# A change to a kernel

A Trainium2 kernel in Tile. Each change is traced through the code before it is run; then its result is given, and at the end why.

## The inputs

From the reference program:

~~~python
kernel_name = 'mk_conv_preact_d2_conv_nchw512_769f76'
~~~

The reference program's inputs, by name, type and shape:

~~~text
x: float32 [2, 512, 64, 64]
L0_conv_dw_w: float32 [512, 1, 3, 3]
L0_conv_dw_b: float32 [512]
L0_conv_ln_g: float32 [512]
L0_conv_ln_b: float32 [512]
L0_conv_off_w: float32 [512, 288]
L0_conv_off_b: float32 [288]
L0_conv_mask_w: float32 [512, 144]
L0_conv_mask_b: float32 [144]
L0_conv_in_w: float32 [512, 512]
L0_conv_in_b: float32 [512]
L0_conv_out_w: float32 [512, 512]
L0_conv_out_b: float32 [512]
L1_conv_Wq: float32 [64, 512]
L1_conv_Wk: float32 [64, 512]
L1_conv_Wv: float32 [512, 512]
L1_conv_align_w: float32 [64]
L1_conv_Wfc: float32 [512, 512]
L1_conv_bfc: float32 [512]
L1_conv_gamma: float32 [512]
L1_conv_beta: float32 [512]
~~~

## The kernel

This version passes the check below. Parts that the changes do not touch are left out, as marked.

~~~python
from collections import deque
from contextlib import ExitStack
from itertools import zip_longest
import concourse.bass as bass
import concourse.tile as tile
from concourse import mybir
from concourse.masks import make_identity
from concourse._compat import with_exitstack
F32 = mybir.dt.float32
I32 = mybir.dt.int32
AF = mybir.ActivationFunctionType
ALU = mybir.AluOpType
AX = mybir.AxisListType
PSUM = bass.MemoryType.PSUM
DRAM = bass.MemoryType.DRAM
P = 128
NB = 2
C = 512
KB = C // P
H = W = 64
S = H * W
# ... lines 22 to 24 left out
G = 16
# ... lines 26 to 29 left out
NCH = S // CH
ROWS = CH // W
# ... lines 32 to 35 left out
DQ = 64
# ... lines 37 to 39 left out
def general_path(ctx: ExitStack, tc: tile.TileContext, t_in: dict, out: bass.AP):
# ... lines 41 to 44 left out
    dram = ctx.enter_context(tc.tile_pool(name="dram", bufs=1, space=DRAM))
# ... lines 46 to 52 left out
    def load_w(name, cols, pool):
# ... lines 54 to 78 left out
    with ExitStack() as l0:
        wp = l0.enter_context(tc.tile_pool(name="l0w", bufs=1))
        big = l0.enter_context(tc.tile_pool(name="l0big", bufs=4))
        cv = l0.enter_context(tc.tile_pool(name="l0conv", bufs=2))
        gp = l0.enter_context(tc.tile_pool(name="l0gather", bufs=4))
        sm = l0.enter_context(tc.tile_pool(name="l0small", bufs=2))
# ... lines 85 to 105 left out
        ones = wp.tile([P, P], F32, name="ones_c")
        nc.vector.memset(ones, 1.0 / C)
        def build_table(n):
            for kb in range(KB):
                raw = []
# ... lines 111 to 237 left out
        def step(queue):
            while queue:
                try:
                    next(queue[0])
                    return
                except StopIteration:
                    queue.popleft()
# ... lines 245 to 305 left out
    with ExitStack() as l1:
        xc = l1.enter_context(tc.tile_pool(name="xc", bufs=10))
        bnp = l1.enter_context(tc.tile_pool(name="bnp", bufs=1))
        gamma = load("L1_conv_gamma", [P, KB], None, bnp)
        beta = load("L1_conv_beta", [P, KB], None, bnp)
        bst = bnp.tile([P, KB, NB * NCH, 6], F32, name="bst")
        last = []
        with ExitStack() as at:
            aw = at.enter_context(tc.tile_pool(name="l1w", bufs=1))
            kv = at.enter_context(tc.tile_pool(name="l1kv", bufs=1))
            wk2 = at.enter_context(tc.tile_pool(name="l1work", bufs=2))
            ps = at.enter_context(tc.tile_pool(name="l1ps", bufs=2, space=PSUM))
            wq = load_w("wqT", DQ, aw)
            wk = load_w("wkT", DQ, aw)
            wfc = load_w("wfcT", C, aw)
            al = load("L1_conv_align_w", [DQ, 1], None, aw)
            bfc = load("L1_conv_bfc", [P, KB], None, aw)
            ones = aw.tile([P, P], F32, name="ones_k")
            nc.vector.memset(ones, 1.0)
            nmz = aw.tile([P, 4, DQ + 1], F32, name="nmz")
            nc.vector.memset(nmz, 0.0)
            wv = xc.tile([P, KB, C], F32, tag="xc", name="wv")
            nc.sync.dma_start(wv, t_in["L1_conv_Wv"].rearrange("(kb p) m -> p kb m", p=P))
            wc = aw.tile([P, KB, C], F32, name="wc")
            for cb in range(KB):
                pw = ps.tile([P, C], F32, tag="mm", name="pw")
                for kb in range(KB):
                    nc.tensor.matmul(
                        pw, wv[:, kb, cb * P : (cb + 1) * P], wfc[:, kb, :],
                        start=(kb == 0), stop=(kb == KB - 1),
                    )
                nc.scalar.copy(wc[:, cb, :], pw)
            for n in range(NB):
# ... lines 339 to 346 left out
                for ch in range(NCH):
# ... lines 348 to 354 left out
                    xs.append(xt)
                    pk = ps.tile([P, CH], F32, tag="mm", name="pk")
                    for kb in range(KB):
                        nc.tensor.matmul(
                            pk[:DQ, :], wk[:, kb, :], xt[:, kb, :], start=(kb == 0), stop=(kb == KB - 1)
                        )
                    nc.scalar.activation(kT[:DQ, ch * CH : (ch + 1) * CH], pk[:DQ, :], AF.Tanh)
                    for sub in range(4):
                        pv = ps.tile([P, C], F32, tag="av", bufs=4, name="pv")
                        for kb in range(KB):
                            nc.tensor.matmul(
                                pv, xt[:, kb, sub * P : (sub + 1) * P], wc[:, kb, :],
# ... lines 367 to 369 left out
                def queries(qb):
# ... lines 371 to 378 left out
                    mx = wk2.tile([P, 4, NCH], F32, name="mx")
                    for qi in range(4):
                        for j in range(NCH):
# ... lines 382 to 391 left out
                    nc.scalar.copy(q[DQ : DQ + 1, :], pn[DQ : DQ + 1, :])
                    return q
                q = queries(0)
                for qb in range(NCH):
                    qn = queries(qb + 1) if qb + 1 < NCH else None
                    av = [ps.tile([P, CH], F32, tag="av", bufs=4, name=f"av{cb}") for cb in range(KB)]
                    tot = wk2.tile([P, CH], F32, name="tot", bufs=1)
                    def probs(kt):
# ... lines 400 to 403 left out
                        if kt == 0:
                            nc.vector.tensor_copy(tot, e)
                        else:
                            nc.vector.tensor_add(tot, tot, e)
# ... lines 408 to 418 left out
                    nc.tensor.matmul(pr, ones, tot, start=True, stop=True)
# ... lines 420 to 422 left out
                    for cb in range(KB):
# ... lines 424 to 430 left out
                        nc.vector.scalar_tensor_tensor(
                            ct[:, cb, :], pf, bfc[:, cb : cb + 1], ct[:, cb, :], ALU.add, ALU.add
                        )
                        nc.vector.bn_stats(bst[:, cb, n * NCH + qb, :], ct[:, cb, :])
                    if n + 1 < NB:
                        nc.sync.dma_start(c0_d[qb], ct)
                    else:
                        last.append(ct)
                    q = qn
        fin = l1.enter_context(tc.tile_pool(name="fin", bufs=4))
# ... lines 441 to 450 left out
        for n in reversed(range(NB)):
            for ch in range(NCH):
                xr = fin.tile([P, KB, CH], F32, name="xr")
                nc.sync.dma_start(xr, x1_d[n][ch])
                if n + 1 < NB:
                    ct = fin.tile([P, KB, CH], F32, name="cr")
                    nc.scalar.dma_start(ct, c0_d[ch])
                else:
                    ct = last[ch]
# ... lines 460 to 467 left out
PR, PC = 4, 8
# ... lines 469 to 472 left out
NW = 25
NSEQ = NB * NCH
SUM_MAX = 1e20
NG = S // P // 4
SLOTS = 7 * (NG + 1)
LEAD = 4
SCORE_MAX = 6.0
@with_exitstack
def kernel_body(ctx: ExitStack, tc: tile.TileContext, t_in: dict, out: bass.AP):
    nc = tc.nc
    keep = ctx.enter_context(tc.tile_pool(name="keep", bufs=1))
    far = keep.tile([P, NSEQ], F32, name="far")
    sums = keep.tile([P, 2, 4 * G], F32, name="sums")
    nc.vector.memset(sums, 0.0)
    al = keep.tile([DQ, 2], F32, name="al_f")
    nc.gpsimd.dma_start(al[:, 0:1], t_in["L1_conv_align_w"])
    nc.vector.tensor_reduce(al[:, 1:2], al[:, 0:1], AX.X, ALU.max, apply_absolute_value=True)
    nc.vector.memset(al[:, 0:1], 1.0 / SCORE_MAX)
    window_path(tc, t_in, out, far, sums)
    with tc.tile_pool(name="flag", bufs=1) as fp, tc.tile_pool(name="flagps", bufs=1, space=PSUM) as fps:
# ... lines 493 to 498 left out
        nc.vector.tensor_reduce(sm1, sums, AX.XY, ALU.max)
# ... lines 500 to 512 left out
    with tc.If(again > 0):
        general_path(tc, t_in, out)
@with_exitstack
def window_path(ctx: ExitStack, tc: tile.TileContext, t_in: dict, out: bass.AP, far: bass.AP, sums: bass.AP):
    nc = tc.nc
    x_v = t_in["x"].rearrange("n (cb p) h w -> n p cb (h w)", p=P)
    out_v = out.rearrange("n (cb p) h w -> n p cb (h w)", p=P)
    const = ctx.enter_context(tc.tile_pool(name="wconst", bufs=1))
    dram = ctx.enter_context(tc.tile_pool(name="wdram", bufs=1, space=DRAM))
    x1_d = [dram.tile([NCH, P, KB, CH], F32, name=f"wx1_{n}") for n in range(NB)]
# ... lines 523 to 530 stand in the diff
        return t
    def load_w(name, cols, pool, **kw):
        return load(name, [P, KB, cols], t_in[name].rearrange("(kb p) m -> p kb m", p=P), pool, **kw)
    gmat = load("gmat", [P, P])
    ident = const.tile([P, P], F32, name="ident")
    make_identity(nc, ident)
    eps = const.tile([P, 1], F32, name="eps")
    nc.vector.memset(eps, EPS)
    stats2 = [const.tile([P, KB, NCH, 6], F32, name=f"stats2_{n}") for n in range(NB)]
# ... lines 540 to 565 left out
    def group_norm(mv, k, small, psum):
        result = []
        for _ in group_norm_steps(mv, k, small, psum, result):
            pass
        return result
    with ExitStack() as l0:
        wp = l0.enter_context(tc.tile_pool(name="w0w", bufs=1))
        io = l0.enter_context(tc.tile_pool(name="w0io", bufs=1))
        cv = l0.enter_context(tc.tile_pool(name="w0conv", bufs=1))
        sm = l0.enter_context(tc.tile_pool(name="w0small", bufs=1))
        ps = l0.enter_context(tc.tile_pool(name="w0ps", bufs=4, space=PSUM))
        xt_d = [dram.tile([WIN, WIN, C], F32, name=f"xt_{n}") for n in range(NB)]
# ... lines 578 to 589 left out
        nc.sync.dma_start(in_w, t_in["L0_conv_in_w"].rearrange("(kb p) m -> p kb m", p=P))
        in_b = load("L0_conv_in_b", [P, KB], t_in["L0_conv_in_b"].rearrange("(kb p) -> p kb", p=P), wp)
# ... lines 592 to 598 left out
        nc.sync.dma_start(om_w0, t_in["om_w"].rearrange("(kb p) m -> p kb m", p=P))
        om_b0 = cv.tile([P, 3 * GP], F32, tag="dT", name="om_b_sb", bufs=2)
        nc.sync.dma_start(om_b0, t_in["om_b"].partition_broadcast(P))
# ... lines 602 to 604 left out
        out_w = load_w("L0_conv_out_w", C, wp)
        out_b = load("L0_conv_out_b", [P, KB], None, wp)
        wv = cv.tile([P, KB, C], F32, tag="dT", name="wv", bufs=2)
        nc.sync.dma_start(wv, t_in["L1_conv_Wv"].rearrange("(kb p) m -> p kb m", p=P))
        wf = [io.tile([P, C], F32, tag="res", name="wf", bufs=4) for _ in range(KB)]
        for kb in range(KB):
            nc.sync.dma_start(wf[kb], t_in["wfcT"][kb * P : (kb + 1) * P, :])
        ones = wp.tile([P, P], F32, name="ones_c")
        nc.vector.memset(ones, 1.0 / C)
# ... lines 614 to 623 left out
        edge = io.tile([P, ROWS + 2, W], F32, name="raw", bufs=3).rearrange("p r c -> p (r c)")[:, :C]
        nc.sync.dma_start(edge, t_in["L0_conv_in_b"].partition_broadcast(P))
        nc.vector.tensor_scalar(edge, edge, -1.0, None, ALU.mult)
        def border():
            for n in range(NB):
# ... lines 629 to 632 left out
        def image_stats(n):
            mv = sm.tile([P, KB, 2], F32, name="gn_mv")
            room = [early[:, 0], early[:, 1], io.tile([P, CH], F32, name="xraw")] if n else []
            pieces, ahead = deque((kb, h) for kb in range(KB) for h in range(NCH)), deque()
            def refill():
                while len(ahead) < 3 and pieces:
                    k2, h2 = pieces.popleft()
                    ahead.append(room[len(pieces) % 3])
# ... lines 641 to 644 left out
            for kb in range(KB):
                st = sm.tile([P, NCH, 6], F32, name="gn_st")
                for h in range(NCH):
                    if n == 0:
                        t = img[kb][:, h * CH : (h + 1) * CH]
                    else:
                        refill()
                        t = ahead.popleft()
# ... lines 653 to 662 left out
        def project(i):
            n, ch = divmod(i, NCH)
# ... lines 665 to 667 left out
            raws = deque()
            def read(kb):
                if i < 3:
                    raws.append(img[kb][:, lo * W : hi * W].rearrange("p (r c) -> p r c", c=W))
                else:
                    t = io.tile([P, ROWS + 2, W], F32, name="raw", bufs=3)
                    nc.sync.dma_start(t[:, : hi - lo, :].rearrange("p r c -> p (r c)"), x_v[n, :, kb, lo * W : hi * W])
                    raws.append(t[:, : hi - lo, :])
# ... lines 676 to 680 left out
            if ch == NCH - 1:
                nc.gpsimd.memset(xn[:, :, ROWS + 1, :], 0.0)
            for kb in range(KB):
                nc.scalar.activation(
                    xn[:, kb, r0 : r0 + hi - lo, :], raws.popleft(),
# ... lines 686 to 690 left out
            for t in range(ROWS // 2):
# ... lines 692 to 699 left out
                nc.scalar.copy(xj, pq)
# ... lines 701 to 704 left out
        def features(i):
# ... lines 706 to 716 left out
            for kb in range(KB):
                for tap in (0, 2, 3, 4, 5, 6, 7, 8):
                    dst, src, wt = tap_of(kb, tap)
                    nc.vector.scalar_tensor_tensor(dst, src, wt, dst, ALU.mult, ALU.add)
                    if tap < 8:
                        yield
                if kb == 1:
                    if i == 1:
                        tot = io.tile([P, ROWS + 2, W], F32, name="raw", bufs=3).rearrange("p r c -> p (r c)")[:, :CH]
                    else:
                        tot = sm.tile([P, CH], F32, tag="tot", name="tot")
                    nc.gpsimd.tensor_add(tot, a[:, 0, :], a[:, 1, :])
                elif kb > 1:
                    nc.gpsimd.tensor_add(tot, tot, a[:, kb, :])
                yield
            def mean_over_c(tot):
                p = ps.tile([P, CH], F32, tag="mm", name="p_mean")
                nc.tensor.matmul(p, ones, tot, start=True, stop=True)
                return p
            mu = mean_over_c(tot)
            yield
            nc.vector.tensor_sub(a, a, mu.unsqueeze(1).to_broadcast([P, KB, CH]))
            f = cv.tile([P, KB, CH], F32, tag="feat", name="feat")
            for kb in range(KB):
                nc.scalar.activation(f[:, kb, :], a[:, kb, :], AF.Square)
                if kb == 1:
                    sq = sm.tile([P, CH], F32, tag="tot", name="sq")
# ... lines 744 to 748 left out
            rstd = sm.tile([P, CH], F32, tag="tot", name="rstd")
# ... lines 750 to 762 left out
        def weights(i):
# ... lines 764 to 817 left out
            at = sm.tile([P, G, 4, 32], F32, tag="tx", name="at")
# ... lines 819 to 829 left out
        def fetch(i, s):
            if i >= NSEQ:
                return
            n, ch = divmod(i, NCH)
            t = io.tile([P, PX, C], F32, name="patch", bufs=2)
            for p in range(PX):
                nc.sync.dma_start(
                    t[:SN, p, :], xt_d[n][ch * ROWS + PR * s : ch * ROWS + PR * s + SY, PC * p : PC * p + SX, :]
                )
            patches[i, s] = t
        def sample(i):
            n, ch = divmod(i, NCH)
            at = [awT[32 * t : 32 * t + NW].rearrange("w g (c s r p) -> w c r g s p", c=2, s=2, r=PR) for t in range(4)]
            for d0 in range(0, PR * PC, 4):
# ... lines 844 to 850 left out
                copy = nc.vector.tensor_copy if i == NSEQ - 1 and d0 % PC else nc.scalar.copy
# ... lines 852 to 858 left out
            for s in range(2):
                xp = patches.pop((i, s))
                for cb in range(KB):
# ... lines 862 to 867 left out
                    for q in range(4):
# ... lines 869 to 872 left out
                        copy = nc.vector.tensor_copy if i == NSEQ - 1 and q % 2 else nc.scalar.copy
# ... lines 874 to 904 left out
        def period(y, v, m, w, f, g, p, more, last):
# ... lines 906 to 942 left out
            for k, steps in enumerate((1, 2, 2, 2)):
                p()
                w(steps)
                if k == 0:
                    if last:
# ... lines 948 to 952 left out
                if k < 3 and (k or not last):
# ... lines 954 to 959 left out
        def next_to_last(y, v, m, w):
# ... lines 961 to 967 left out
            for _ in range(4):
# ... lines 969 to 977 left out
        def last_period(y, v, m, _):
# ... lines 979 to 981 left out
            for steps in (2, 2, 2, 1):
                m(2)
                y(steps)
                next(norm, None)
            for _ in range(8):
                m()
                next(norm, None)
            for _ in norm:
                pass
        def value_weights():
            for cb in range(KB):
                pw = ps.tile([P, C], F32, tag="mm", name="pw")
                for kb in range(KB):
                    nc.tensor.matmul(
                        pw, wv[:, kb, cb * P : (cb + 1) * P], wf[kb], start=(kb == 0), stop=(kb == KB - 1)
                    )
                t = io.tile([P, C], F32, tag="xj", name="wc_part", bufs=2)
                nc.scalar.copy(t, pw)
# ... lines 1000 to 1012 left out
        later, y, f = image_stats(1), Chain(sample, NSEQ), Chain(features, 2)
        def more():
            next(later, None)
        with tc.manual_schedule():
            p0, p1, p2 = [Chain(project, i) for i in range(3)]
            f0, f1, v, products = Chain(features, 0), Chain(features, 1), Chain(weights, 0), value_weights()
# ... lines 1019 to 1029 left out
            next(products)
            p1()
            f1(2)
            next(products)
# ... lines 1034 to 1046 left out
            next(products)
# ... lines 1048 to 1054 left out
            fetch(0, 0)
            fetch(0, 1)
# ... lines 1057 to 1072 left out
            next(products)
            run(output_bias())
            v()
            for i in range(NSEQ):
                if i == NCH - 3:
                    run(later)
                    for k, name in enumerate(("wkT", "wqT", "wkT")):
                        nc.sync.dma_start(wkq[:, :, k, :], t_in[name].rearrange("(kb p) m -> p kb m", p=P))
                    for h in range(2):
                        nc.sync.dma_start(al[h * DQ : (h + 1) * DQ, :], t_in["L1_conv_align_w"])
                w, m, g = Chain(weights, i + 1), Chain(sample, i), Chain(features, i + 3)
# ... lines 1084 to 1090 left out
    with ExitStack() as l1, tc.manual_schedule():
        HC = C // 2
        HQ = CH // 2
        ring = l1.enter_context(tc.tile_pool(name="w1ring", bufs=38, reuse_waits="tile"))
        bnp = l1.enter_context(tc.tile_pool(name="w1bnp", bufs=1))
        bst = bnp.tile([P, KB, NB * NCH, 6], F32, name="bst")
# ... lines 1097 to 1099 left out
        def piece(name, shape=(P, 2, CH)):
            return ring.tile(list(shape), F32, tag="r", name=name)
        kept = {}
        waiting = deque((n, qb, h) for n in reversed(range(NB)) for qb in range(NCH) for h in range(2))
        ready = deque()
        def fetch(new):
            n, qb, h = waiting.popleft()
            xr = new("xr")
            nc.sync.dma_start(xr, x1_d[n][qb][:, 2 * h : 2 * h + 2, :])
            ct = None
            if n + 1 < NB or qb < NCH - 2:
                ct = new("cr")
                nc.sync.dma_start(ct, c_d[n][qb][:, 2 * h : 2 * h + 2, :])
            ready.append((n, qb, h, ct, xr))
        with ExitStack() as inner:
            wk = inner.enter_context(tc.tile_pool(name="w1work", bufs=1))
            ps = inner.enter_context(tc.tile_pool(name="w1ps", bufs=1, space=PSUM))
            def bank(name):
                return ps.tile([P, 4, HQ], F32, tag="A", name=name, bufs=3)
# ... lines 1119 to 1121 left out
                def tile(self, shape, dtype, tag, name):
                    return pair_bank(name)[:, 0, :]
            ones = bnp.tile([P, P], F32, name="ones_k")
            nc.vector.memset(ones, 1.0)
            def normalize(t, k0, sc, bi):
                for r in range(2):
                    k = k0 + r
                    nc.scalar.activation(
                        t[:, r, :], t[:, r, :], AF.Identity, bias=bi[:, k : k + 1], scale=sc[:, k : k + 1]
                    )
            def load_chunk(n, ch, queue, name="xt"):
                halves = [piece(name) for _ in range(2)]
# ... lines 1134 to 1136 left out
            def load_pixels(n, i, queue):
                return [load_chunk(n, 2 * i + h, queue) for h in range(2)]
            def sum_pixels(engine, pair):
                (a_lo, a_hi), (b_lo, b_hi) = pair
                s = [piece("xs") for _ in range(4)]
                engine.tensor_add(s[0], b_lo, b_hi)
                engine.tensor_sub(s[1], s[0], a_lo)
                engine.tensor_sub(s[2], a_lo, b_lo)
                engine.tensor_sub(s[3], a_hi, s[1])
                return s
            def value_output():
                t = [piece("wc") for _ in range(2)]
# ... lines 1149 to 1151 left out
            def sum_value_output(wc):
                b = [x.rearrange("p r (l c) -> p l r c", l=2) for x in wc]
                t = [piece("wcs", (P, 2, 2, HC)) for _ in range(2)]
                nc.vector.tensor_sub(t[0][:, 0], b[0][:, 1], b[0][:, 0])
                nc.vector.tensor_sub(t[0][:, 1], b[1][:, 1], t[0][:, 0])
# ... lines 1157 to 1191 stand in the diff
                for h in range(2):
                    nc.sync.dma_start(q[h * DQ : (h + 1) * DQ], q_d[n][k])
                return q
            class Chunk:
                def __init__(self, n, k):
                    self.n, self.k = n, k
# ... lines 1198 to 1203 stand in the diff
            def transform(t):
                x = blocks(t)
                nc.vector.tensor_sub(x[:, 1], x[:, 1], x[:, 0])
            def produce(c, key, g):
                h, qh = ROW[key]
                i, u = divmod(g, 2)
                p = pair_bank("pS")
                for a in range(2):
                    r = slice(a * DQ, (a + 1) * DQ)
                    nc.tensor.matmul(
                        p[:, a, :], keys[r, i, (2 * u + h) * P : (2 * u + h + 1) * P], c.q[r, qh, :], start=True, stop=True
                    )
                e = piece("e")
# ... lines 1217 to 1227 stand in the diff
                nc.vector.tensor_add(t1, t1, c.e["e3", g])
                if g < NG:
                    add_total(c, 1, t1)
            def settle(c, key, g):
                e = c.e[key, g]
                transform(e)
                if key in ("e0", "e2"):
                    add_total(c, 0, e)
# ... lines 1236 to 1247 stand in the diff
                for h in range(2):
                    c.e[f"e{2 * h + qh}", NG] = x[h]
            def norm_residual(c, qh):
                for h in range(2):
                    normalize(c.e[f"e{2 * h + qh}", NG], 2 * h, *norms[c.n])
            def scale_residual(c, qh):
                for h in range(2):
                    t = c.e[f"e{2 * h + qh}", NG]
                    nc.vector.tensor_mul(t, t, rin[:, qh, :].unsqueeze(1).to_broadcast([P, 2, CH]))
                    transform(t)
                if qh:
                    second_row(c, NG)
            def inner_sums(c, p, g):
                x = blocks(c.e[ORDER[p][0], g])
                t = wk.tile([P, 3, HQ], F32, name="tt", bufs=LEAD + 1)
                nc.vector.tensor_sub(t[:, 0], x[:, 1], x[:, 3])
# ... lines 1264 to 1270 stand in the diff
            def products(c, p, g, v, t):
                if g == 0:
                    c.acc = bank("accx"), bank("accy")
                ax, ay = c.acc
                x = blocks(c.e[ORDER[p][0], g])
                for out, blk, op, first, final in (
# ... lines 1277 to 1280 left out
                ):
                    nc.tensor.matmul(out, v[:, blk, :], op, start=(first and g == 0), stop=(final and g == NG))
            def first_copy(c):
                ax, ay = c.acc
                u = wk.tile([P, HQ], F32, name="u")
                nc.scalar.copy(u, ax[:, 0])
                return u
            def finish(c, t, ch, qh):
                nc.vector.tensor_mul(t, t, rin[:, qh, :].unsqueeze(1).to_broadcast([P, 2, CH]))
                for r in range(2):
                    cb = 2 * ch + r
                    nc.scalar.activation(t[:, r, :], t[:, r, :], AF.Identity, bias=bfc[:, cb : cb + 1])
                yield
                qb = 2 * c.k + qh
                for r in range(2):
                    nc.vector.bn_stats(bst[:, 2 * ch + r, c.n * NCH + qb, :], t[:, r, :])
                yield
                if c.n + 1 == NB and c.k + 1 == NCH // 2:
                    kept[qb, ch] = t
                else:
                    nc.sync.dma_start(c_d[c.n][qb][:, 2 * ch : 2 * ch + 2, :], t)
            def collect(c, p, u, acc):
                ax, ay = acc
                t = piece("ct")
                y = blocks(t)
                bc = [P, 2, HQ]
                nc.vector.tensor_add(y[:, 0:2], u.unsqueeze(1).to_broadcast(bc), ax[:, 1:3])
                nc.vector.tensor_add(y[:, 2:4], y[:, 1].unsqueeze(1).to_broadcast(bc), ay[:, 0:2])
                nc.vector.tensor_add(y[:, 1], y[:, 3], ay[:, 2])
                nc.vector.tensor_sub(y[:, 2:4], y[:, 2:4], ay[:, 3].unsqueeze(1).to_broadcast(bc))
# ... lines 1311 to 1314 left out
                elif p == 1:
                    nc.vector.tensor_add(t, t, m["all"])
                    yield
                    yield from finish(c, t, 0, 0)
                elif p == 2:
                    nc.vector.tensor_add(t, t, m["all"])
                    m["low"] = t
                elif p == 3:
                    nc.vector.tensor_add(t, t, m.pop("all"))
                    m["high"] = t
                elif p == 4:
                    nc.vector.tensor_add(m["low"], m["low"], t)
                    nc.vector.tensor_add(m["high"], m["high"], t)
                elif p == 5:
                    high = m.pop("high")
                    nc.vector.tensor_add(high, high, t)
                    nc.vector.tensor_add(t, t, m["low"])
                    yield
                    for _ in zip_longest(finish(c, high, 0, 1), finish(c, t, 1, 1)):
                        yield
                else:
                    nc.vector.tensor_add(t, t, m.pop("low"))
                    yield
                    yield from finish(c, t, 1, 0)
            EVENTS = {}
            for g, l in enumerate((9, 10, 12, 13, 14, 16, 17, 18)):
                EVENTS.setdefault(g - 18, []).append(("e0", g))
                EVENTS.setdefault(g - 9, []).append(("e2", g))
                EVENTS.setdefault(g, []).append(("e3", g))
                EVENTS.setdefault(l, []).append(("e1", g))
            class Attention:
                def __init__(self, n):
                    self.n = n
                    self.chunks = [Chunk(n, k) for k in range(NCH // 2)]
                    self.v, self.t, self.open, self.ends = {}, {}, [], []
                def before(self, l, c):
                    for done in self.open:
                        settle(*done)
                    self.open = []
                    for key, g in EVENTS.get(l, ()):
                        produce(c, key, g)
                        self.open.append((c, key, g))
                def sums(self, s):
                    if s < NCH // 2 * SLOTS:
                        k, l = divmod(s, SLOTS)
                        self.t[s] = inner_sums(self.chunks[k], *divmod(l, NG + 1))
                def fetch(self, s):
                    if s < NCH // 2 * SLOTS:
                        self.v[s] = load_values(self.n, *divmod(s % SLOTS, NG + 1))
                def at(self, l, c, s):
                    if l in (-7, 8):
                        load_residual(c, int(l > 0))
                    if l in (-3, 11):
                        norm_residual(c, int(l > 0))
                    if l in (5, 23):
                        spread_total(c, int(l > 5))
                        scale_residual(c, int(l > 5))
                    if l in (7, 25):
                        nc.vector.reciprocal(rin[:, int(l > 7), :], rin[:, int(l > 7), :])
                    if l in (6, 24):
                        self.sums(s + 2)
                    if 30 <= l < 31 + NG:
                        nc.vector.tensor_add(c.e["e3", l - 30], c.e["e0", l - 30], c.e["e3", l - 30])
                    if 40 <= l < 41 + NG:
                        nc.vector.tensor_sub(c.e["e2", l - 40], c.e["e2", l - 40], c.e["e3", l - 40])
                def slot(self, s):
                    k, l = divmod(s, SLOTS)
                    c = self.chunks[k]
                    nxt = self.chunks[k + 1] if k + 1 < NCH // 2 else None
                    self.fetch(s + 3)
                    if l % (NG + 1) == 0 and self.ends:
                        next(self.ends[-1], None)
                    self.before(l, c)
                    if nxt and l >= 43:
                        if l == 43:
                            nxt.q = load_queries(self.n, k + 1)
                        self.before(l - SLOTS, nxt)
                        self.at(l - SLOTS, nxt, s)
                    self.at(l, c, s)
                    if l + LEAD not in (8, 26):
                        self.sums(s + LEAD)
                    if l in (4, 22):
                        total(c, int(l > 4))
                    p, g = divmod(l, NG + 1)
                    products(c, p, g, self.v.pop(s), self.t.pop(s))
                    for e in self.ends[:-1] if g == 0 else self.ends:
                        next(e, None)
                    if g == NG:
                        self.ends = self.ends[-1:] + [collect(c, p, first_copy(c), c.acc)]
                def rest(self):
# ... lines 1405 to 1434 stand in the diff
                for k in range(KB):
                    nc.vector.bn_aggr(mv[:, k, :], stats2[1][:, k, :, :].rearrange("p a b -> p (a b)"))
                yield
                yield from group_norm_steps(mv, KB, bnp, Bank(), norms[1])
            norms = [norm0, []]
            later = second_norm()
            for x in pixels[0]:
                for h in range(2):
# ... lines 1443 to 1477 stand in the diff
                            nc.tensor.matmul(
                                pk[:, h, :], wkq[:, kb, h : h + 2].rearrange("p h d -> p (h d)"),
                                pixels[i][h][kb // 2][:, kb % 2, :], start=(kb == 0), stop=(kb == KB - 1),
                            )
                    qt = piece("qt", (P, CH))
                    for h in range(2):
                        rk, rq = slice(h * DQ, (h + 1) * DQ), slice((1 - h) * DQ, (2 - h) * DQ)
                        nc.scalar.activation(qt[rq], pk[rq, h, :], AF.Tanh)
                        nc.scalar.activation(keys[rk, i, :], pk[rk, h, :], AF.Tanh)
# ... lines 1487 to 1540 stand in the diff
                            pixels[0] = load_pixels(n + 1, 0, nc.sync)
                        if l == 49:
                            wc = value_output()
                        if l == 51:
                            wcs = sum_value_output(wc)
                        if l in (52, 53):
                            for h in range(2):
# ... lines 1548 to 1555 stand in the diff
            fetch(lambda name: fin.tile([P, 2, CH], F32, tag="f", name=name))
        bmv = bnp.tile([P, KB, 2], F32, name="bmv")
        for kb in range(KB):
            nc.vector.bn_aggr(bmv[:, kb, :], bst[:, kb, :, :].rearrange("p a b -> p (a b)"))
        bsc = bnp.tile([P, KB], F32, name="bsc")
# ... lines 1561 to 1566 left out
        while ready:
            n, qb, h, ct, xr = ready.popleft()
            ct = kept.pop((qb, h)) if ct is None else ct
# ... lines 1570 to 1576 left out
            if waiting:
                fetch(piece if len(waiting) % 4 else lambda name: fin.tile([P, 2, CH], F32, tag="f", name=name))
def _arrays(inputs):
# ... lines 1580 to 1590 left out
    d["wqT"], d["wkT"], d["wfcT"] = (a[f"L1_conv_{k}"].T for k in ("Wq", "Wk", "Wfc"))
# ... lines 1592 to 1602 left out
def kernel(**inputs):
# ... lines 1604 to 1610 left out
    out = nc.dram_tensor("out_0", (NB, C, H, W), F32, kind="ExternalOutput").ap()
# ... lines 1612 to 1615 left out
~~~

## The check

Each version is built for the chip and then run in the instruction-level simulator with its race detector on. The run must end, and the outputs must be finite and agree with the reference within bounds. A version can fail by a data race, a semaphore race, a deadlock, NaN or inf, wrong values, a read of memory that it has not written, or a refusal by the build. The simulator fills memory that was never written with NaN and refuses most reads of bytes that still belong to an earlier tile. Tile gives a tile its slot at its first write; tiles of one tag take their slots in the order in which the code first writes them, while other ready work may be reordered; a deadlock over slots is found when the kernel is built.

## Change 1, to the kernel above

~~~diff
--- before.py
+++ after.py
@@ -523,8 +523,8 @@
     c_d = [dram.tile([NCH, P, KB, CH], F32, name=f"wc{n}") for n in range(NB)]
     wc_d = dram.tile([P, KB, C], F32, name="wvfc")
     q_d = [[dram.tile([DQ, 2, CH], F32, name=f"wq{n}_{k}") for k in range(NCH // 2)] for n in range(NB)]
-    v_d = [[[dram.tile([P, 7, P], F32, name=f"wv{n}_{g}_{j}") for j in range(7)] for g in range(NG)] for n in range(NB)]
-    w_d = [dram.tile([P, 7, P], F32, name=f"ww{j}") for j in range(7)]
+    v_d = [[dram.tile([7, P, 7, P], F32, name=f"wv{n}_{g}") for g in range(NG)] for n in range(NB)]
+    w_d = dram.tile([7, P, 7, P], F32, name="ww")
     def load(name, shape, src=None, pool=const, **kw):
         t = pool.tile(shape, F32, name=f"{name}_sb", **kw)
         nc.sync.dma_start(t, t_in[name] if src is None else src)
@@ -1157,35 +1157,33 @@
                 nc.vector.tensor_sub(t[1][:, 0], b[1][:, 1], b[0][:, 1])
                 nc.vector.tensor_sub(t[1][:, 1], t[0][:, 1], b[1][:, 0])
                 return t
-            def forms(raw, store):
-                for j in (0, 3, 1, 5):
-                    nc.vector.tensor_add(raw[j][:, 1, :], raw[j][:, 1, :], raw[j][:, 3, :])
-                yield
-                def finish(j):
-                    t = raw.pop(j)
-                    nc.vector.tensor_sub(t[:, 4, :], t[:, 0, :], t[:, 1, :])
-                    nc.vector.tensor_add(t[:, 5:7, :], t[:, 4, :].unsqueeze(1).to_broadcast([P, 2, P]), t[:, 2:4, :])
-                    nc.sync.dma_start(store[j], t[:, :7, :])
-                def combine(j, a, b):
-                    raw[j] = piece("vform", (P, 8, P))
-                    nc.vector.tensor_sub(raw[j][:, :4, :], raw[a][:, :4, :], raw[b][:, :4, :])
-                nc.vector.tensor_sub(raw[3][:, :4, :], raw[3][:, :4, :], raw[5][:, :4, :])
-                combine(2, 0, 3)
-                yield
-                finish(0)
-                yield
-                combine(4, 1, 2)
-                finish(1)
-                yield
-                combine(6, 5, 2)
-                finish(3)
-                yield
-                finish(2)
-                finish(5)
-                yield
-                finish(4)
-                yield
-                finish(6)
+            def filling(even, odd, store):
+                def finish(x, at, k):
+                    o = wk.tile([P, 2, 3, P], F32, tag="tt", name="vsum", bufs=LEAD + 1)[:, :k]
+                    nc.vector.tensor_sub(o[:, :, 0, :], x[:, :, 0, :], x[:, :, 1, :])
+                    nc.vector.tensor_add(
+                        o[:, :, 1:3, :], o[:, :, 0, :].unsqueeze(2).to_broadcast([P, k, 2, P]), x[:, :, 2:4, :]
+                    )
+                    to = store[at : at + k].rearrange("j p b m -> p j b m")
+                    nc.sync.dma_start(to[:, :, 0:4, :], x)
+                    nc.sync.dma_start(to[:, :, 4:7, :], o)
+                for x in (even, odd):
+                    nc.vector.tensor_add(x[:, :, 1, :], x[:, :, 1, :], x[:, :, 3, :])
+                yield
+                finish(odd, 2, 2)
+                yield
+                nc.vector.tensor_sub(even[:, 1], even[:, 1], odd[:, 1])
+                yield
+                mid = piece("vform", (P, 2, 4, P))[:, :1]
+                nc.vector.tensor_sub(mid[:, 0], even[:, 0], even[:, 1])
+                yield
+                finish(even, 0, 2)
+                yield
+                finish(mid, 4, 1)
+                yield
+                nc.vector.tensor_sub(odd, odd, mid.to_broadcast([P, 2, 4, P]))
+                yield
+                finish(odd, 5, 2)
             keys = wk.tile([P, NCH // 2, CH], F32, name="keys")
             def load_queries(n, k):
                 q = wk.tile([P, 2, CH], F32, name="q")
@@ -1198,6 +1196,7 @@
                     self.e, self.tot, self.m, self.q = {}, {}, {}, None
             ROW = {"e0": (0, 0), "e1": (0, 1), "e2": (1, 0), "e3": (1, 1)}
             ORDER = (("e0", 0), ("e2", 1), ("e1", 6), ("e3", 4), ("e3", 2), ("e0", 3), ("e2", 5))
+            PLACE = (0, 2, 4, 1, 5, 3, 6)
             rin = wk.tile([P, 2, CH], F32, name="rin")
             def blocks(t):
                 return t.rearrange("p a (s q) -> p (a s) q", s=2)
@@ -1217,11 +1216,13 @@
                 nc.scalar.activation(e.rearrange("p a q -> p (a q)"), p.rearrange("p a q -> p (a q)"), AF.Exp)
                 c.e[key, g] = e
             def add_total(c, qh, t):
-                if qh in c.tot:
-                    nc.gpsimd.dma_start(c.tot[qh], t, accum_op=ALU.add)
+                parts = c.tot.setdefault(qh, [])
+                if len(parts) == 2:
+                    nc.gpsimd.dma_start(parts[0], t, accum_op=ALU.add)
+                    parts.reverse()
                 else:
-                    c.tot[qh] = piece("tot")
-                    nc.vector.tensor_copy(c.tot[qh], t)
+                    parts.append(piece("tot"))
+                    nc.gpsimd.dma_start(parts[-1], t)
             def second_row(c, g):
                 t0, t1 = c.e["e0", g], c.e["e1", g]
                 nc.vector.tensor_sub(t0, t1, t0)
@@ -1236,12 +1237,13 @@
                 if key == "e1":
                     second_row(c, g)
             def total(c, qh):
-                t = c.tot[qh]
+                t, u = c.tot[qh]
+                nc.vector.tensor_add(t, t, u)
                 nc.vector.tensor_add(t[:, 1, :], t[:, 1, :], t[:, 0, :])
                 nc.vector.tensor_add(t[:, 1, HQ:], t[:, 1, HQ:], t[:, 0, :HQ])
             def spread_total(c, qh):
                 p = pair_bank("pr")[:, 0, :]
-                nc.tensor.matmul(p, ones, c.tot.pop(qh)[:, 1, :], start=True, stop=True)
+                nc.tensor.matmul(p, ones, c.tot.pop(qh)[0][:, 1, :], start=True, stop=True)
                 nc.scalar.copy(rin[:, qh, :], p)
             def load_residual(c, qh):
                 x = load_chunk(c.n, 2 * c.k + qh, nc.sync, "xq")
@@ -1264,7 +1266,7 @@
                 nc.vector.tensor_add(t[:, 1:3], t[:, 0].unsqueeze(1).to_broadcast([P, 2, HQ]), x[:, 0:3:2])
                 return t
             def load_values(n, p, g):
-                j = ORDER[p][1]
+                j = PLACE[ORDER[p][1]]
                 t = wk.tile([P, 7, P], F32, name="v", bufs=4)
                 nc.sync.dma_start(t, v_d[n][g][j] if g < NG else w_d[j])
                 return t
@@ -1405,30 +1407,41 @@
                     for e in self.ends:
                         for _ in e:
                             pass
-            def values(n, i, t, pair, s, wc, wcs, raw):
+            def values(t, pair, s, wc, wcs, x, between):
                 cols = slice(t * P, (t + 1) * P)
                 (a_lo, a_hi), (b_lo, b_hi) = pair
                 bx, by = bank("pvx"), bank("pvy")
-                for out, a, b in (
-                    (bx[:, 0], a_lo, wc[0][:, :, :HC]), (bx[:, 1], a_hi, wc[1][:, :, :HC]), (bx[:, 2], s[1], wcs[0][:, 1]),
-                    (by[:, 0], s[3], wc[1][:, :, HC:]), (by[:, 1], s[2], wcs[1][:, 0]), (by[:, 2], s[0], wcs[0][:, 0]),
-                    (by[:, 3], b_hi, wcs[1][:, 1]),
-                ):
+                def product(out, a, b):
                     for r in range(2):
                         nc.tensor.matmul(out, a[:, r, cols], b[:, r, :], start=(r == 0), stop=(r == 1))
-                ta, tb = piece("vform", (P, 8, P)), piece("vform", (P, 8, P))
-                raw[1 if t % 2 else 0], raw[5 if t % 2 else 3] = ta, tb
-                va, vb = [x[:, :4, :].rearrange("p (k c) m -> p k (c m)", k=2) for x in (ta, tb)]
+                product(bx[:, 0], a_lo, wc[0][:, :, :HC])
+                product(bx[:, 1], a_hi, wc[1][:, :, :HC])
+                product(bx[:, 2], s[1], wcs[0][:, 1])
                 u = piece("u", (P, 4, HQ))
+                nc.scalar.copy(u[:, 0], bx[:, 0])
+                between(0)
+                product(by[:, 1], s[2], wcs[1][:, 0])
+                product(by[:, 2], s[0], wcs[0][:, 0])
+                product(by[:, 0], s[3], wc[1][:, :, HC:])
+                product(by[:, 3], b_hi, wcs[1][:, 1])
+                va, vb = [x[:, j].rearrange("p (k c) m -> p k (c m)", k=2) for j in range(2)]
                 bc = [P, 2, HQ]
-                nc.scalar.copy(u[:, 0], bx[:, 0])
                 nc.vector.tensor_add(va[:, 0], u[:, 0], bx[:, 1])
                 nc.vector.tensor_add(u[:, 1], u[:, 0], bx[:, 2])
+                between(1)
                 nc.vector.tensor_add(u[:, 2:4], u[:, 1].unsqueeze(1).to_broadcast(bc), by[:, 1:3])
                 nc.vector.tensor_add(vb, u[:, 3].unsqueeze(1).to_broadcast(bc), by[:, 0:2])
                 nc.vector.tensor_sub(va[:, 1], u[:, 2], by[:, 3])
+                between(2)
             pixels = {0: load_pixels(0, 0, nc.scalar)}
             wc = value_output()
+            weights = [piece("wform", (P, 2, 4, P)) for _ in range(2)]
+            for h in range(2):
+                for j in range(2):
+                    nc.sync.dma_start(
+                        weights[h][:, j].rearrange("p (r c) m -> p r (c m)", r=2),
+                        t_in["wfcT"].rearrange("(h r p) m -> h p r m", p=P, r=2)[h][:, :, j * HC : (j + 1) * HC],
+                    )
             pixels[1] = load_pixels(0, 1, nc.sync)
             def second_norm():
                 mv = bnp.tile([P, KB, 2], F32, name="mv2")
@@ -1443,35 +1456,26 @@
                     normalize(x[h], 2 * h, *norms[0])
             psums = {0: sum_pixels(nc.vector, pixels[0])}
             wcs = sum_value_output(wc)
+            fill = deque([filling(*weights, w_d)])
+            def step(count):
+                while fill and count:
+                    if next(fill[0], 0) == 0:
+                        fill.popleft()
+                    else:
+                        count -= 1
+            EARLY = {
+                (1, 0, 2): ("e0", 0), (1, 1, 2): ("e0", 1), (1, 2, 2): ("e0", 2), (1, 3, 2): ("e0", 3),
+                (2, 0, 2): ("e0", 4), (2, 1, 2): ("e0", 5), (2, 2, 2): ("e2", 0), (2, 3, 2): ("e2", 1),
+                (3, 0, 2): ("e0", 6), (3, 1, 0): ("e0", 7), (3, 1, 2): ("e2", 2), (3, 2, 0): ("e2", 3),
+                (3, 2, 2): ("e2", 4), (3, 3, 0): ("e2", 5), (3, 3, 1): ("e2", 6), (3, 3, 2): ("e2", 7),
+            }
             for n in range(NB):
                 at = Attention(n)
                 first = at.chunks[0]
-                pending = []
-                early_events = deque(
-                    (l, key, g) for l in range(-18, 0) for key, g in EVENTS.get(l, ())
-                )
-                def early_scores():
-                    for done in at.open:
-                        settle(*done)
-                    at.open = []
-                    if early_events:
-                        _, key, g = early_events.popleft()
-                        produce(first, key, g)
-                        at.open.append((first, key, g))
                 for i in range(NCH // 2):
                     if 0 < i < 3 or n and i == 0:
                         k = i + 1 if i else 1
-                        pixels[k] = load_pixels(n, k, nc.scalar if n else nc.sync)
-                    if i == 1:
-                        load_w = {}
-                        if n == 0:
-                            for j, hr, hc in ((0, 0, 0), (3, 0, 1), (1, 1, 0), (5, 1, 1)):
-                                load_w[j] = piece("vform", (P, 8, P))
-                                nc.sync.dma_start(
-                                    load_w[j][:, :4, :].rearrange("p (r c) m -> p r (c m)", r=2),
-                                    t_in["wfcT"].rearrange("(h r p) m -> h p r m", p=P, r=2)[hr][:, :, hc * HC : (hc + 1) * HC],
-                                )
-                            pending.append(forms(load_w, w_d))
+                        pixels[k] = load_pixels(n, k, nc.gpsimd)
                     pk = pair_bank("pk")
                     for h in range(2):
                         for kb in range(KB):
@@ -1487,54 +1491,48 @@
                     nc.scalar.activation(qt, qt, AF.Identity, scale=al)
                     for h in range(2):
                         nc.sync.dma_start(q_d[n][i][:, h, :], qt[(1 - h) * DQ : (2 - h) * DQ, :])
-                    if i == 1:
+                    if i == 0:
                         first.q = load_queries(n, 0)
-                    raw = {}
+                    if i:
+                        psums[i] = sum_pixels(nc.vector, pixels[i])
                     for t in range(4):
                         if t % 2 == 0:
-                            raw = {}
-                        values(n, i, t, pixels[i], psums[i], wc, wcs, raw)
-                        for _ in range(4 if t % 2 == 0 else 0):
-                            if pending:
-                                if next(pending[0], 0) == 0:
-                                    pending.pop(0)
+                            raw = []
+                        raw.append(piece("vform", (P, 2, 4, P)))
+                        def between(stage):
+                            event = EARLY.get((i, t, stage))
+                            if event:
+                                for done in at.open:
+                                    settle(*done)
+                                produce(first, *event)
+                                at.open = [(first, *event)]
+                            if stage:
+                                step(2)
+                        values(t, pixels[i], psums[i], wc, wcs, raw[-1], between)
+                        if t in (1, 2) and i + 1 < NCH // 2:
+                            for h in range(2):
+                                normalize(pixels[i + 1][t - 1][h], 2 * h, *norms[n])
                         if t % 2:
-                            while pending:
-                                if next(pending[0], 0) == 0:
-                                    pending.pop(0)
-                            pending.append(forms(raw, v_d[n][2 * i + t // 2]))
-                            for _ in range(4):
-                                next(pending[0], None)
-                        for _ in range({5: 1, 7: 2, 11: 2, 12: 1}.get(4 * i + t, 0) if n == 0 else 0):
-                            next(later, None)
-                        if t in (0, 1) and i + 1 < NCH // 2:
-                            for h in range(2):
-                                normalize(pixels[i + 1][t][h], 2 * h, *norms[n])
-                            if t:
-                                psums[i + 1] = sum_pixels(nc.gpsimd, pixels[i + 1])
-                        if i == 2 and t or i == 3:
-                            early_scores()
-                        if i == 3 and t > 0:
-                            early_scores()
-                    if i == 3:
-                        while early_events:
-                            early_scores()
+                            fill.append(filling(*raw, v_d[n][2 * i + t // 2]))
+                        if i == 3 and t == 2:
+                            for s in range(3):
+                                at.fetch(s)
+                            for s in range(2):
+                                at.sums(s)
                     pixels.pop(i)
                     psums.pop(i)
-                at.at(-7, first, -7)
-                at.at(-3, first, -3)
-                for g in pending:
-                    for _ in g:
-                        pass
-                for done in at.open:
-                    settle(*done)
-                at.open = []
-                for s in range(3):
-                    at.fetch(s)
-                for s in range(LEAD):
+                for s in range(2, LEAD):
                     at.sums(s)
                 for s in range(NCH // 2 * SLOTS):
+                    if s == 0:
+                        at.at(-7, first, s)
+                    if s == 2:
+                        at.at(-3, first, s)
                     at.slot(s)
+                    if s < 5:
+                        step(2)
+                    if n == 0 and s in (90, 92, 94, 96, 98, 100):
+                        next(later, None)
                     l = s - (NCH // 2 - 1) * SLOTS
                     if n + 1 < NB:
                         if l == 47:
@@ -1548,8 +1546,10 @@
                                 normalize(pixels[0][l - 52][h], 2 * h, *norms[n + 1])
                         if l == 55:
                             psums[0] = sum_pixels(nc.vector, pixels[0])
-                    elif l >= 47 and waiting:
-                        fetch(piece)
+                    elif l >= 28 and waiting:
+                        live = 6 + sum(last + g >= l for last in (18, 41, 45, 54) for g in range(NG + 1))
+                        if live + 2 * len(ready) + 2 <= 36:
+                            fetch(piece)
                 at.rest()
         fin = l1.enter_context(tc.tile_pool(name="w1fin", bufs=10, reuse_waits="tile"))
         while waiting and len(ready) < 20:
~~~

### Trace

1. Hunks in order:
 - `v_d`, `w_d`: one DRAM tile `[7, P, 7, P]` each instead of seven.
 - `forms` becomes `filling`: takes `[P, 2, 4, P]` pieces, writes sums into `wk` tag `tt`, stores pairs.
 - `PLACE` is added and `load_values` indexes through it.
 - `add_total`: two ring pieces per `qh`, filled by gpsimd DMAs; `total` and `spread_total` read both.
 - `values`: matmuls reordered, `between` hooks added, output into one piece.
 - Main loop: `weights` loaded early, `EARLY` table, `step`, `first.q` at `i == 0`, pixel loads on gpsimd, fetch and sums moved earlier, `later` moved to slots 90 to 100, a new live count for the tail fetch.

2. Do the places match? The old names were j0, j3 from even t and j1, j5 from odd t. `finish(odd, 2, 2)` puts j1 at 2 and j5 at 3. After `even[:, 1] - odd[:, 1]`, `finish(even, 0, 2)` puts j0 at 0 and j3 at 1. `mid` = j0 - j3 = j2 goes to 4; `odd - mid` gives j4 at 5 and j6 at 6. `PLACE = (0, 2, 4, 1, 5, 3, 6)` indexed by j gives exactly these. The later overwrite of `odd` follows its DMA read as a tracked WAR. The values agree.

3. Is each `v_d[n][g]` written before its read? `filling` has 7 yields plus an end; a tile pair gives 4 calls of `step(2)`, so each group finishes during the next pair. Group 7 is appended after (3,3) and stepped after slots 0 to 3: steps 1-2, 3-4, 5-6, then 7 and the end. Place 0 of group 7 is stored after slot 2; slot 4 fetches s = 7. Groups 0 to 2, fetched at (3,2), are long complete. Written in time.

4. Does tag `tt` (5 slots, 768 floats per partition both ways) jam? During slot 0 the tiles t0 to t4 live; `products(0)` frees t0 and `vsum` takes that slot. At slot 1 `sums(5)` waits for the vsum DMA, which depends only on DVE work already issued. After slot 2 two vsums share one free slot in turn, again through a DMA already queued. No cycle appears here.

5. Are the new operands legal? `add_total` uses gpsimd for `accum_op`; the Trainium skill ties accumulate during DMA to SWDGE, which gpsimd is. Consecutive accumulates into one part are tile accesses that Tile orders by semaphore. The first two calls fill `parts` by plain DMA, so no unwritten byte is read. Reads of PSUM in `values` take one PSUM input per VectorE instruction (`u` is SBUF). These are legal.

6. What does a second total piece do to the ring of 38 slots? Constants: NG = 4096/128/4 = 8, SLOTS = 63. Live pieces at the start of slot l = 18 of a chunk:
 - e0: g = 0..7 produced at l = -18..-11, plus residual g = 8 from l = -7; needed again in p = 5 (l = 45 on): 9.
 - e2: g = 0..7 at l = -9..-2, plus g = 8; needed in p = 6: 9.
 - e3: g = 0..7 at l = 0..7, plus g = 8 loaded at l = 8; needed in p = 3 and 4: 9.
 - e1: produced at 9, 10, 12, 13, 14, 16, 17 so far (g = 0..6), plus g = 8 loaded at l = 8; first used by products in p = 2, l = 18: 8.
 Sum 35.
 - `m["all"]`, the p = 0 result, needed through p = 3: 1.
 - `c.tot[1]`: `second_row` calls `add_total(c, 1, t1)` from the settle of e1,0 (slot 10) and e1,1 (slot 11); both parts stay until `total` at l = 22 and `spread_total` at l = 23. Old count 1, new count 2.
 Old sum 37; new sum 38. The ring is full.

7. Which piece is asked for next? At slot 18, l % 9 == 0, so `next(self.ends[-1], None)` starts `collect` for p = 1, queued at the end of slot 17. It does `t = piece("ct")` and writes it with `nc.vector.tensor_add(y[:, 0:2], ...)`. Before the change this was the 38th piece; now it is the 39th and must wait for a release.

8. Which release could serve it? e0, e2, e3 and `all` have later readers. The tot parts end at l = 22 and 23, and `total` is VectorE work behind this blocked `collect`. The earliest candidate is e1,0, whose last reader is `products` at slot 18.

9. Can `products(18)` run while `collect` waits? It opens `c.acc = bank("accx"), bank("accy")` at g == 0. `bank` is tag "A" with `bufs=3`. The p = 1 accumulators still hold two, because `collect` reads `ax[:, 1:3]`, `ay[:, 0:2]`, `ay[:, 2]` and `ay[:, 3]`. So `accx` takes the third bank and `accy` needs one that only `collect` for p = 1 frees. The operand list of `products` is left out; outputs are three blocks of `ax` (`first_copy` and `collect` read 0 and 1:3) and four of `ay`, fed by four blocks of e and three of t, so at least one e operand should go to `ay`. Hence e1,0 is not released before `accy` is writable.

10. Could another piece be free instead? The previous chunk's last `collect` is advanced every slot from l = 1 and has issued its output DMA long before 18. p = 0's piece is `all` itself. Could e1,7 jump ahead? It is the next piece of the same tag, written after `ct`, and would only consume a slot. The cycle stands: `ct` waits for e1,0, e1,0 for the accy matmuls, accy for `collect`, `collect` for `ct`.

11. The remaining places: the tail count starts at l >= 28, beyond this peak, and caps itself. `EARLY` contains all e0 and e2 with g = 0..7, matching the former queue. The pixel loads on gpsimd take no more pieces than before.

12. Weighing: the values, places and fill order hold. The extra `tot` piece raises the peak by one at l = 18 of each chunk, exactly where the ring had a single slot left for `ct`, and the three banks of tag "A" close the cycle. It does not depend on timing, so the build should report a slot deadlock. The unseen lines at 1277 and 1311 leave some doubt.

Verdict before the run: it deadlocks (chance of passing: 16 in 100).

### Result

The version deadlocked.

~~~text
DeadlockException: Deadlock detected!
Tile ct_8392 (needed by I-8393, InstTensorTensor from kernel.py::1309) is waiting for a slot of tag 'r' of pool 'w1ring' (bufs=38); all of that tag's slots are held by ct_8210, e_7383, e_7428, e_7477, e_7525, e_7602, e_7646, e_7694, e_7742, e_7811, e_7832, e_7862, e_7886, e_7913, e_7946, e_7963, e_7983, e_8008, e_8035, e_8060, e_8088, e_8112, e_8130, e_8155, e_8176, e_8218, e_8242, e_8280, e_8301, e_8322, e_8355, e_8376, tot_8237, tot_8259, xq_7997, xq_7998, xq_8192, xq_8193.
Tile v_8418 (needed by I-8419, InstDMACopy from kernel.py::1271) is waiting for a slot of tag 'v' (without tag= or offset=, a tile's tag is its name) of pool 'w1work' (bufs=4); all of that tag's slots are held by v_8334, v_8350, v_8367, v_8390.
Tile accy_8410 (needed by I-8414, InstMatmult from kernel.py::1284) is waiting for a slot of tag 'A' of pool 'w1ps' (bufs=3); all of that tag's slots are held by accx_8223, accx_8409, accy_8224.
If the tiles on a line above must be live at the same time, raise bufs= for their tag or give some of them another tag.
  line 1612, in kernel: with tile.TileContext(nc) as tc:
~~~

## Trying a fix

Steps 6 to 10 found it: the holders are 31 `e` and four `xq` pieces, `ct_8210` and `tot_8237`, `tot_8259`. `ct_8392` needs a 39th slot, and `accy_8410` closes the cycle. Row 1 must keep one total piece; row 0 ends before this peak.

~~~diff
--- before.py
+++ after.py
@@ -1218,5 +1218,5 @@
             def add_total(c, qh, t):
                 parts = c.tot.setdefault(qh, [])
-                if len(parts) == 2:
+                if len(parts) == 2 - qh:
                     nc.gpsimd.dma_start(parts[0], t, accum_op=ALU.add)
                     parts.reverse()
@@ -1238,6 +1238,7 @@
                     second_row(c, g)
             def total(c, qh):
-                t, u = c.tot[qh]
-                nc.vector.tensor_add(t, t, u)
+                t = c.tot[qh][0]
+                if qh == 0:
+                    nc.vector.tensor_add(t, t, c.tot[qh][1])
                 nc.vector.tensor_add(t[:, 1, :], t[:, 1, :], t[:, 0, :])
                 nc.vector.tensor_add(t[:, 1, HQ:], t[:, 1, HQ:], t[:, 0, :HQ])
~~~

Row 1 holds one piece again, so 37 are live when `ct` asks for the 38th; `collect` then frees the accumulators and `products` frees e1,0 for the last `e1`. Row 0 keeps two alternating parts, gone after l = 5. Accumulates into one part stay ordered, and no space is added. The second image's start and the tail fetch, beyond the old deadlock, remain the main risk. Chance of passing: 77 in 100.

The patched version passed the check.

The run confirms that 38 slots suffice with one row 1 total; the patched version was not run on a chip. The patch cures the fault for the check. It gives up row 1's second part, so its accumulates into one piece wait for one another. "Row 1 must keep one total piece" is too strong: joining its parts before l = 18, or later `e1` events in `EVENTS`, would also lower the peak. The two edits were run only together.

## Why change 1 failed

The rule comes from the message: tiles of one tag that must be live together may not number more than the slots that `bufs` gives. Before the change, `add_total` kept one piece per `qh`. That left the last slot for the p = 1 result, and its `collect` could free the banks on which the next release depends. The wait for `v` only queues behind this cycle.

On a chip. The build stops while the instructions are being ordered, so no program exists and nothing reaches a chip.

The trace in hindsight. The forecast was right, and steps 6 to 9 decided it: the recount gives the message's 38. One slip is in step 1: `spread_total` does not read both parts but only `c.tot.pop(qh)[0]`, after `total` has added the other; the count does not rest on it.

Step 9 inferred by counting blocks, since the operand lines are left out, that an e1,0 operand goes to `ay`. The message confirms that a matmul waits for `accy_8410`, though it does not name that operand. Step 10's claim about the previous chunk was not tested by the failing build, whose one held `ct` besides the awaited one is `m["all"]` of the same chunk. The patched version passed with every chunk in it, which agrees with that claim but does not test it alone. Step 12's "of each chunk" follows from the shared code; the failing build stops at the first such peak. No second fault showed.

To carry over. When a change adds one long-lived piece to a shared ring, count every live piece at the slot where the next one is first written, and check whether the release that it waits for depends on anything, such as a PSUM bank, that the same waiting work must free.
